# A change to a kernel

A Trainium2 kernel in raw Bass. Each change is traced through the code before it is run; then its result is given, and at the end why.

## The inputs

From the reference program:

~~~python
kernel_name = 'mk_adaln_ffn_d1_seqx_r8_1f7107'
~~~

The reference program's inputs, by name, type and shape:

~~~text
x: float32 [32, 32, 256]
itok_B_1_198: int32 [32]
L0_cond_weights: float32 [200, 32, 32]
L0_ffn_gate_w: float32 [256, 8]
L0_ffn_w1: float32 [8, 256, 1024]
L0_ffn_b1: float32 [8, 1024]
L0_ffn_w2: float32 [8, 1024, 256]
L0_ffn_b2: float32 [8, 256]
L0_ffn_wd: float32 [8, 256, 32]
L0_ffn_wu: float32 [8, 32, 256]
L0_ffn_sw1: float32 [256, 1024]
L0_ffn_sb1: float32 [1024]
L0_ffn_sw2: float32 [1024, 256]
L0_ffn_sb2: float32 [256]
L0_ffn_swd: float32 [256, 32]
L0_ffn_swu: float32 [32, 256]
~~~

## The kernel

This version passes the check below. Parts that the changes do not touch are left out, as marked.

~~~python
from contextlib import ExitStack
import concourse.bass as bass
from concourse import mybir
F32 = mybir.dt.float32
F32R = mybir.dt.float32r
BF16 = mybir.dt.bfloat16
I32 = mybir.dt.int32
U32 = mybir.dt.uint32
ALU = mybir.AluOpType
ACT = mybir.ActivationFunctionType
AX_X = mybir.AxisListType.X
P = 128
B, C, D = 32, 32, 256
T = B * C
NT = T // P
SPT = P // C
E, K = 8, 2
H = 4 * D
RANK = 32
CAP = int(T * 1.25 / E)
SLOTS = K * CAP
SHARED_SCALE = 0.2
KD = D // P
NF = H // P
HT = NF + 1
HALF = T // 2
HTILES = HALF // P
ROW = D + 4
VALUES = 3
ST = (SLOTS + P - 1) // P
ST_ROWS = [min(P, SLOTS - s * P) for s in range(ST)]
CHUNKS = 4
LATE_LO = 1
FC = H // CHUNKS
FT = NF // CHUNKS
FEW = 2 * P + P // 4
STEP = P // 8
COUNT_AT = 4
ROWS_FROM = E // 2
STEPS_AT = (2, 4)
SIZES = [FEW - STEP * sum(r >= s for s in STEPS_AT) for r in range(E)]
WARM_UP = 7
ACT_DIAG = 1
PAST_END = float(1 << 20)
N_BIAS1, N_SBIAS1 = E * NF, NF
N_BIAS = N_BIAS1 + N_SBIAS1
LOW = 3 * RANK
LOW_GATE = LOW + 2 * E
def build(nc, x, itok, cond_w, gate_w, w1, b1, w2, b2, wd, wu, sw1, sb1, sw2, sb2, swd, swu, out, slot_rows, cond_rows):
    with ExitStack() as ctx:
        def sb(name, shape, dt=F32):
            return ctx.enter_context(nc.sbuf_tensor(name, shape, dt))
        def bank(name):
            return ctx.enter_context(nc.psum_tensor(name, [P, 512], F32))
        def sem(name):
            return ctx.enter_context(nc.semaphore(name))
        hid_ps = [bank(f"hid_ps{i}") for i in range(3)]
        y_ps = [bank(f"y_ps{i}") for i in range(2)]
        turn_ps = [bank(f"turn_ps{i}") for i in range(2)]
        row_ps = bank("row_ps")
        ident = sb("ident", [P, P])
        before = sb("before", [P, P], BF16)
# ... lines 63 to 83 left out
        logits = sb("logits", [P, NT, E])
        expd = sb("expd", [P, NT, E])
# ... lines 86 to 105 left out
        slot_src = sb("slot_src", [P, E, ST], I32)
        gate_raw = sb("gate_raw", [P, KD, E])
        bias_rows = sb("bias_rows", [P, P])
        bias_t = sb("bias_t", [P, N_BIAS])
        less_high = sb("less_high", [P, 1])
        empty_row = sb("empty_row", [P, D])
        x_in = sb("x_in", [P, NT, D])
        cond_g = sb("cond_g", [B, C * C])
        cond_diag = sb("cond_diag", [P, NT, P])
        token_row = sb("token_row", [P, NT, D])
        base = sb("base", [P, NT, D])
        xct_h = sb("xct_h", [P, KD, T], F32R)
        xct_l = sb("xct_l", [P, KD, T], F32R)
# ... lines 119 to 130 left out
        w2_raw = sb("w2_raw", [P, NF, D])
# ... lines 132 to 134 left out
        wd_h = [sb(f"wd_h{i}", [P, KD, 3, RANK], F32R) for i in range(2)]
        wd_l = [sb(f"wd_l{i}", [P, KD, 3, RANK], F32R) for i in range(2)]
        w2_h = [sb(f"w2_h{i}", [P, NF, D], F32R) for i in range(2)]
        w2_l = [sb(f"w2_l{i}", [P, NF, D], F32R) for i in range(2)]
        wu_s = [sb(f"wu_s{i}", [P, D], F32R) for i in range(2)]
        gelu_f = sb("gelu_f", [P, 3, HALF])
        scores = gelu_f[0:2 * E, :, :].rearrange("p r n -> p (r n)")[:, 0:T]
        cond_t = gelu_f[0:C, :, :].rearrange("p r n -> p (r n)")[:, 0:C * B]
        hid_h = sb("hid_h", [P, NF, HALF], F32R)
        hid_l = sb("hid_l", [P, NF, HALF], F32R)
        low_s = sb("low_s", [P, HALF], F32R)
        itok_in = sem("itok_in")
        x_loaded = [sem(f"x_loaded{h}") for h in range(2)]
# ... lines 148 to 151 left out
        w2_in = sem("w2_in")
# ... lines 153 to 164 left out
        cond_turned = sem("cond_turned")
        diag_dve = sem("diag_dve")
        diag_act = sem("diag_act")
        xct_made = sem("xct_made")
        xct_hi = sem("xct_hi")
        xct_lo = sem("xct_lo")
        rows_made = sem("rows_made")
        rows_copied = sem("rows_copied")
        rows_zero = sem("rows_zero")
        low_ready = sem("low_ready")
        gate_hi = sem("gate_hi")
        gate_lo = sem("gate_lo")
        logits_made = sem("logits_made")
        scores_copied = sem("scores_copied")
        bias_turned = sem("bias_turned")
        bias_ready = sem("bias_ready")
        route = sem("route")
        centred = sem("centred")
        expd_made = sem("expd_made")
        chosen_made = sem("chosen_made")
# ... lines 185 to 200 left out
        w2_hi = sem("w2_hi")
        w2_lo = sem("w2_lo")
# ... lines 203 to 205 left out
        hid_gelu = sem("hid_gelu")
# ... lines 207 to 228 left out
        wd_v = wd.rearrange("e (k p) r -> e p k r", p=P)
        def hid_count(u, j):
            return u * HT + (j + 1)
        def hid_before(v):
            return v * HT
        def wd_pair(v, par):
            if v > 0:
                return wd_h[par][:, :, :, :], wd_l[par][:, :, :, :]
            return [w[:, :, 0:LOW].rearrange("p k (g r) -> p k g r", g=3) for w in (low_gate_h, low_gate_l)]
        def made_count(u, j):
            if u == 1 and j == 0:
                return 2
            return hid_count(u, j) + (1 if u == 0 and j > 0 else 0)
        def hid_ring(u):
            return hid_ps + [row_ps, y_ps[1]] if u == 0 else hid_ps
        def hid_bank(u, j):
            return turn_ps[1] if u == 1 and j == 0 else hid_ring(u)[j % len(hid_ring(u))]
        rows_bank = [y_ps[0], y_ps[1], row_ps]
        rows_tiles = [ST - 1] + list(range(ST - 1))
        TURNED_AT = 2
        def y_before(v):
            return 2 * HTILES + sum(KD if e < ROWS_FROM else ST for e in range(v - 2))
        block = ctx.enter_context(nc.Block())
        @block.sync
        def _(sp):
            at_rank = {}
            def load_first(v):
                if v == 1:
                    sp.wait_ge(order_known, 1)
                at_rank[v] = sp.value_load(order[0:1, v - 1:v], min_val=0, max_val=E - 1)
                e = at_rank[v]
                sp.wait_ge(w1_lo, v * CHUNKS)
                sp.dma_start(w1_raw[:, :, :], w1_v[e]).then_inc(w1_in, 16)
                sp.wait_ge(wd_lo, v)
                sp.dma_start(wd_raw[:, :, :], wd_v[e]).then_inc(wd_in, 16)
                sp.wait_ge(wu_lo, v)
                for g in range(3):
                    sp.dma_start(wu_raw[g * RANK:(g + 1) * RANK, :], wu[e]).then_inc(wu_in, 16)
                sp.dma_start(wu_raw[LOW:LOW + 2, :], b2[e].partition_broadcast(2)).then_inc(wu_in, 16)
            def load_second(v):
                sp.wait_ge(w2_lo, v * CHUNKS)
                sp.dma_start(w2_raw[:, :, :], w2_v[at_rank[v]]).then_inc(w2_in, 16)
            sp.dma_start(itok_col[:, :], itok.rearrange("(b a) -> b a", a=1)).then_inc(itok_in, 16)
            sp.dma_start(x_in[:, 0:HTILES, :], x_v[:, 0:HTILES, :]).then_inc(x_loaded[0], 16)
            sp.dma_start(gate_raw[:, :, :], gate_w.rearrange("(k p) e -> p k e", p=P)).then_inc(gate_in, 16)
            sp.dma_start(wd_raw[:, :, :], swd.rearrange("(k p) r -> p k r", p=P)).then_inc(wd_in, 16)
            sp.wait_ge(cond_in, 16)
            sp.dma_start(x_in[:, HTILES:NT, :], x_v[:, HTILES:NT, :]).then_inc(x_loaded[1], 16)
            sp.dma_start(w1_raw[:, :, H // 2:H], sw1_v[:, :, H // 2:H]).then_inc(w1b_in, 16)
            sp.dma_start(w2_raw[:, :, :], sw2.rearrange("(t p) f -> p t f", p=P)).then_inc(w2_in, 16)
            for g in range(3):
                sp.dma_start(wu_raw[g * RANK:(g + 1) * RANK, :], swu).then_inc(wu_in, 16)
            sp.wait_ge(rows_zero, 1)
            sp.dma_start(wu_raw[LOW:LOW + 2, :], sb2.partition_broadcast(2)).then_inc(wu_in, 16)
            for h in range(2):
                sp.wait_ge(rows_copied, (h + 1) * NT // 4)
                half = slice(h * HTILES, (h + 1) * HTILES)
                sp.dma_start(x_rows_v[:, half, :], token_row[:, half, :]).then_inc(x_rows_out[h], 16)
            load_first(1)
            load_second(1)
            sp.wait_ge(empty_made, 1)
            sp.dma_start(spare_v, empty_row[0:64, :].unsqueeze(1).to_broadcast([64, SLOTS // 64, D])).then_inc(spare_out, 16)
            for h in range(2):
                sp.wait_ge(base_done, (h + 1) * HTILES)
                sp.dma_start(out_v[:, h * HTILES:(h + 1) * HTILES, :],
                             base[:, h * HTILES:(h + 1) * HTILES, :]).then_inc(base_out, 16)
                if h == 0:
                    load_first(2)
                    load_second(2)
            for e in range(2, E):
                load_first(e + 1)
                load_second(e + 1)
            sp.wait_ge(spare_out, 16)
            sp.wait_ge(base_out, 32)
            sp.wait_ge(combined, 16 * ST * E)
        @block.gpsimd
        def _(pool):
# ... lines 306 to 334 left out
            def wd_hi_part(v, par):
                if v >= 2:
                    pool.wait_ge(hid_made, hid_before(v))
                pool.wait_ge(wd_in, 16 * (v + 1))
                pool.tensor_copy(wd_pair(v, par)[0], wd_raw[:, :, :].unsqueeze(2).to_broadcast(
                    [P, KD, 3, RANK])).then_inc(wd_hi, 1)
            def wu_hi_part(v, par):
                if v >= 2:
                    pool.wait_ge(y_made, y_before(v))
                pool.wait_ge(wu_in, 64 * (v + 1))
                pool.tensor_copy(wu_s[par][:, :], wu_raw[:, :]).then_inc(wu_hi, 1)
            def gather(e, par):
                if e >= 2:
                    pool.wait_ge(slots_turned, (e - 1) * KD)
                for s in range(ST):
                    n = ST_ROWS[s]
                    pool.indirect_dma_start(
                        out=slot_in[par][0:n, s, :], out_offset=None, in_=x_rows,
                        in_offset=bass.IndirectOffsetOnAxis(ap=slot_src[0:n, e, s:s + 1].bitcast(U32),
                                                            axis=0)).then_inc(slots_in[par], 16)
            def combine(e, par):
                pool.wait_ge(y_weighted, e * ST + 1)
                if e > 0:
                    pool.wait_ge(combined, e * (16 * ST))
                for i, s in enumerate(rows_tiles if e >= ROWS_FROM else range(ST)):
                    n = ST_ROWS[s]
                    if i > 0:
                        pool.wait_ge(y_weighted, e * ST + i + 1)
                    pool.indirect_dma_start(
                        out=out, out_offset=bass.IndirectOffsetOnAxis(ap=slot_tok[0:n, e, s:s + 1].bitcast(U32), axis=0),
                        in_=y_row[0:n, s, :], in_offset=None,
                        compute_op=ALU.add).then_inc(combined, 16)
            wd_hi_part(0, 0)
            wu_hi_part(0, 0)
            ranks = [0]
            def rank(ins):
                ranks[0] += 1
                ins.then_inc(ranking, 1)
                pool.wait_ge(ranking, ranks[0])
            def rank_experts():
# ... lines 375 to 409 left out
            def period(e, par, split=True):
                if split and e + 2 < E:
                    gather(e + 2, par)
                if split:
                    wd_hi_part(e + 2, par)
                    wu_hi_part(e + 2, par)
                if e == 1:
                    pool.wait_ge(base_out, 32)
                    pool.wait_ge(spare_out, 16)
                if e > 0:
                    combine(e - 1, 1 - par)
# ... lines 421 to 425 left out
        def _(act):
            act.dma_start(w1_raw[:, :, 0:H // 2], sw1_v[:, :, 0:H // 2]).then_inc(w1_in, 16)
            act.dma_start(bias_rows[0:N_BIAS1, :], b1.rearrange("e (t p) -> (e t) p", p=P)).then_inc(biases_in, 16)
            act.dma_start(bias_rows[N_BIAS1:N_BIAS1 + N_SBIAS1, :],
                          sb1.rearrange("(t p) -> t p", p=P)).then_inc(biases_in, 16)
            def w1_chunk(v, par, c):
                if c == 0:
                    act.wait_ge(w1_in, 16 * (v + 1))
                act.activation(w1_h[par][:, :, c * FC:(c + 1) * FC], w1_raw[:, :, c * FC:(c + 1) * FC],
                               ACT.Copy).then_inc(w1_hi, 1)
            def w2_chunk(v, par, c):
                if c == 0:
                    act.wait_ge(w2_in, 16 * (v + 1))
                    if v >= 2:
                        act.wait_ge(y_made, y_before(v))
                act.activation(w2_h[par][:, c * FT:(c + 1) * FT, :], w2_raw[:, c * FT:(c + 1) * FT, :],
                               ACT.Copy).then_inc(w2_hi, 1)
            act.wait_ge(gate_in, 16)
            act.activation(low_gate_h[:, :, LOW:LOW + E], gate_raw[:, :, :], ACT.Copy).then_inc(gate_hi, 1)
            for c in range(CHUNKS // 2):
                w1_chunk(0, 0, c)
            act.wait_ge(diag_zero, 1)
            act.wait_ge(cond_turned, 1)
            for g in range(SPT - ACT_DIAG, SPT):
                rows = slice(g * C, (g + 1) * C)
                act.activation(cond_diag[rows, :, rows], diag_v[:, g, :, :], ACT.Copy).then_inc(diag_act, 1)
            act.wait_ge(bias_turned, 1)
            act.activation(bias_t[:, :], row_ps[:, 0:N_BIAS], ACT.Copy).then_inc(bias_ready, 1)
            def xct_hi_half(h):
                for k in range(KD):
                    act.wait_ge(xct_made, h * KD + k + 1)
                    src = hid_ps[k] if h == 0 else turn_ps[k]
                    act.activation(xct_h[:, k, h * HALF:(h + 1) * HALF], src[:, :], ACT.Copy).then_inc(xct_hi, 1)
            row_banks = [y_ps[0], y_ps[1], row_ps, hid_ps[2]]
            def copy_rows(b):
                act.wait_ge(rows_made, b + 1)
                act.activation(token_row[:, 2 * b:2 * b + 2, :],
                               row_banks[b][:, :].rearrange("p (t f) -> p t f", t=2), ACT.Copy).then_inc(rows_copied, 1)
            xct_hi_half(0)
            act.wait_ge(w1b_in, 16)
            w1_chunk(0, 0, CHUNKS // 2)
            xct_hi_half(1)
            w1_chunk(0, 0, CHUNKS // 2 + 1)
            copy_rows(0)
            w2_chunk(0, 0, 0)
            copy_rows(1)
            w2_chunk(0, 0, 1)
            copy_rows(2)
            copy_rows(3)
            for c in range(CHUNKS // 2, CHUNKS):
                w2_chunk(0, 0, c)
            act.wait_ge(centred, 1)
            act.activation(expd[:, :, :], logits[:, :, :], ACT.Exp).then_inc(expd_made, 1)
            def gelu_tile(u, j, n, bias):
                act.wait_ge(hid_made, made_count(u, j))
                if u == 1 and j == 0:
                    act.wait_ge(y_made, HTILES)
                if u == 0 and j < 3:
                    pass
                else:
                    act.wait_ge(hid_split, hid_count(u, j) - 3)
                src = hid_bank(u, j)
                if j == 0:
                    act.activation(gelu_f[2 * RANK:3 * RANK, 0, 0:n], src[2 * RANK:3 * RANK, 0:n], ACT.Gelu)
                    act.activation(low_s[0:LOW, 0:n], src[0:LOW, 0:n], ACT.Gelu).then_inc(hid_gelu, 1)
                else:
                    act.activation(gelu_f[:, j % 3, 0:n], src[:, 0:n], ACT.Gelu, bias=bias(j - 1))
                    act.activation(hid_h[:, j - 1, 0:n], src[:, 0:n], ACT.Gelu, bias=bias(j - 1)).then_inc(hid_gelu, 1)
            def slots_hi_part():
                for k in range(KD):
                    act.activation(xs_h[:, k, :], turn_ps[k][:, 0:SLOTS], ACT.Copy).then_inc(slots_hi, 1)
            shared_bias = lambda f: bias_t[:, N_BIAS1 + f:N_BIAS1 + f + 1]
            for j in range(HT):
                gelu_tile(0, j, HALF, shared_bias)
                if j == COUNT_AT:
                    act.wait_ge(pos_made, 1)
                    act.activation(used_raw[:, :, :], turn_ps[0][:, NT * K * E:(NT + 1) * K * E].rearrange(
                        "p (k e) -> p k e", k=K), ACT.Copy).then_inc(used_copied, 1)
            for j in range(HT):
                gelu_tile(1, j, HALF, shared_bias)
                if j % 2 == 1:
                    w1_chunk(1, 1, j // 2)
            for c in range(CHUNKS):
                w2_chunk(1, 1, c)
            act.wait_ge(slots_turned, KD)
            slots_hi_part()
            act.wait_ge(bias_sorted, 1)
            def period(e, par, split=True):
                for j in range(HT):
                    gelu_tile(e + 2, j, SLOTS, lambda f: bias_s[:, e, f:f + 1])
                if split:
                    for c in range(CHUNKS):
                        w1_chunk(e + 2, par, c)
                        if c == 1:
                            act.wait_ge(slots_turned, e * KD + 2 * KD)
                            slots_hi_part()
                    for c in range(CHUNKS):
                        w2_chunk(e + 2, par, c)
                for m in range(KD if e < ROWS_FROM else 0):
                    act.wait_ge(y_made, 2 * HTILES + (e * KD + (m + 1)))
                    act.activation(y_t[:, m, :], y_ps[m][:, 0:SLOTS], ACT.Copy).then_inc(y_copied, 1)
            period(0, 0)
            for e in range(1, E - 1):
                period(e, e % 2)
            period(7, 1, split=False)
        @block.vector
        def _(dve):
            dve.memset(wu_raw[LOW:P, :], 0.0).then_inc(rows_zero, 1)
            dve.memset(cond_diag[:, :, :], 0.0).then_inc(diag_zero, 1)
            dve.memset(less_high[:, :], 0.0)
            dve.memset(low_s[LOW:P, :].bitcast(F32), 0.0).then_inc(low_ready, 1)
            dve.wait_ge(low_ready, 1)
            dve.memset(less_high[RANK:2 * RANK, :], -1.0)
            dve.memset(less_high[LOW:LOW + 1, :], -1.0)
# ... lines 540 to 543 left out
            dve.tensor_tensor(low_gate_h[:, :, LOW + E:LOW_GATE], gate_raw[:, :, :],
                              low_gate_h[:, :, LOW:LOW + E].bitcast(F32), ALU.subtract).then_inc(gate_lo, 1)
            def w1_chunk(c, par, v):
                dve.wait_ge(w1_hi, v * CHUNKS + c + 1)
                cols = slice(c * FC, (c + 1) * FC)
                dve.tensor_tensor(w1_l[par][:, :, cols], w1_raw[:, :, cols], w1_h[par][:, :, cols].bitcast(F32),
                                  ALU.subtract).then_inc(w1_lo, 1)
            def w2_chunk(c, par, v):
                dve.wait_ge(w2_hi, v * CHUNKS + c + 1)
                rows = slice(c * FT, (c + 1) * FT)
                dve.tensor_tensor(w2_l[par][:, rows, :], w2_raw[:, rows, :], w2_h[par][:, rows, :].bitcast(F32),
                                  ALU.subtract).then_inc(w2_lo, 1)
            def wd_part(par, v):
                dve.wait_ge(wd_hi, v + 1)
                hi, lo = wd_pair(v, par)
                dve.tensor_tensor(lo, wd_raw[:, :, :].unsqueeze(2).to_broadcast([P, KD, 3, RANK]), hi.bitcast(F32),
                                  ALU.subtract).then_inc(wd_lo, 1)
            def wu_part(par, v):
                dve.wait_ge(wu_hi, v + 1)
                dve.wait_ge(low_ready, 2)
                dve.scalar_tensor_tensor(out=wu_s[par][:, :], in0=wu_s[par][:, :].bitcast(F32), scalar=less_high[:, 0:1],
                                         in1=wu_raw[:, :], op0=ALU.mult, op1=ALU.add).then_inc(wu_lo, 1)
            def split_tile(u, j, n):
                dve.wait_ge(hid_gelu, hid_count(u, j))
                if j == 0:
                    lo = slice(2 * RANK, 3 * RANK)
                    dve.tensor_tensor(low_s[lo, 0:n], gelu_f[lo, 0, 0:n], low_s[lo, 0:n].bitcast(F32),
                                      ALU.subtract).then_inc(hid_split, 1)
                else:
                    dve.tensor_tensor(hid_l[:, j - 1, 0:n], gelu_f[:, j % 3, 0:n], hid_h[:, j - 1, 0:n].bitcast(F32),
                                      ALU.subtract).then_inc(hid_split, 1)
# ... lines 575 to 583 left out
            def xct_lo_half(h):
                for k in range(KD):
                    dve.wait_ge(xct_hi, h * KD + k + 1)
                    src = hid_ps[k] if h == 0 else turn_ps[k]
                    cols = slice(h * HALF, (h + 1) * HALF)
                    dve.tensor_tensor(xct_l[:, k, cols], src[:, :], xct_h[:, k, cols].bitcast(F32),
                                      ALU.subtract).then_inc(xct_lo, 1)
            def copy_scores(h):
                dve.wait_ge(hid_made, made_count(h, 0))
                dve.tensor_copy(scores[:, h * HALF:(h + 1) * HALF], hid_bank(h, 0)[LOW:LOW_GATE, :]).then_inc(scores_copied, 1)
            xct_lo_half(0)
            w1_chunk(CHUNKS // 2, 0, 0)
            xct_lo_half(1)
            copy_scores(0)
            w1_chunk(CHUNKS // 2 + 1, 0, 0)
            copy_scores(1)
            for c in range(CHUNKS // 2):
                w2_chunk(c, 0, 0)
            steps = [0]
            def step(ins):
                steps[0] += 1
                ins.then_inc(route, 1)
                dve.wait_ge(route, steps[0])
            def over_e(ap):
                return ap.unsqueeze(2).to_broadcast([P, NT, E])
# ... lines 609 to 611 left out
            step(dve.tensor_reduce(top[:, :], logits[:, :, :], AX_X, ALU.max))
            dve.tensor_tensor(logits[:, :, :], logits[:, :, :], over_e(top[:, :]), ALU.subtract).then_inc(centred, 1)
            def choose(k):
                if k == 0:
                    dve.wait_ge(expd_made, 1)
                    step(dve.tensor_reduce(denom[:, :], expd[:, :, :], AX_X, ALU.add))
                    step(dve.reciprocal(denom[:, :], denom[:, :]))
                    dve.wait_ge(consts, 11)
                else:
                    step(dve.scalar_tensor_tensor(out=expd[:, :, :], in0=chosen[:, :, 0, :], scalar=-4.0,
                                                  in1=expd[:, :, :], op0=ALU.mult, op1=ALU.add))
                step(dve.tensor_reduce(top[:, :], expd[:, :, :], AX_X, ALU.max))
                step(dve.tensor_tensor(is_top[:, :, :], expd[:, :, :], over_e(top[:, :]), ALU.is_equal))
                step(dve.tensor_tensor(is_top[:, :, :], is_top[:, :, :], rank_of[:, :, :], ALU.mult))
                step(dve.tensor_reduce(best[:, :], is_top[:, :, :], AX_X, ALU.max))
                step(dve.tensor_tensor(chosen[:, :, k, :], rank_of[:, :, :], over_e(best[:, :]), ALU.is_equal))
                step(dve.tensor_tensor(weight[:, :, k], top[:, :], denom[:, :], ALU.mult))
            def make_values():
                dve.engine_nop().then_inc(chosen_made, 1)
                step(dve.tensor_copy(values[:, :, :, 1].bitcast(F32R), weight[:, :, :]))
                step(dve.tensor_tensor(values[:, :, :, 2], weight[:, :, :], values[:, :, :, 1], ALU.subtract))
            def place_tokens():
                dve.wait_ge(pos_made, 1)
                step(dve.tensor_scalar(used[:, :, :], turn_ps[0][:, NT * K * E:(NT + 1) * K * E].rearrange(
                    "p (k e) -> p k e", k=K), float(CAP), None, ALU.min))
                step(dve.tensor_tensor(is_top[:, :, :], used[:, 0:1, :].to_broadcast([P, NT, E]),
                                       chosen[:, :, 1, :], ALU.mult))
                step(dve.tensor_reduce(best[:, :], is_top[:, :, :], AX_X, ALU.add))
                step(dve.tensor_tensor(picked[:, :, :, :],
                                       turn_ps[0][:, 0:NT * K * E].rearrange("p (t k e) -> p t k e", t=NT, k=K),
                                       chosen[:, :, :, :], ALU.mult))
                step(dve.tensor_reduce(pos[:, :, :], picked[:, :, :, :], AX_X, ALU.add))
                step(dve.tensor_scalar(slot_f[:, :, :], pos[:, :, :], float(CAP), PAST_END, ALU.is_ge, ALU.mult))
                step(dve.tensor_tensor(pos[:, :, 1], pos[:, :, 1], best[:, :], ALU.add))
                step(dve.tensor_tensor(slot_of[:, :, :], pos[:, :, :], slot_f[:, :, :], ALU.add))
                step(dve.tensor_scalar(tile_past[:, :, :], slot_of[:, :, :], float(P), None, ALU.is_ge))
                step(dve.scalar_tensor_tensor(out=tile_of[:, :, :], in0=slot_of[:, :, :], scalar=float(2 * P),
                                              in1=tile_past[:, :, :], op0=ALU.is_ge, op1=ALU.add))
                dve.scalar_tensor_tensor(out=place_of[:, :, :], in0=tile_of[:, :, :], scalar=-float(P),
                                         in1=slot_of[:, :, :], op0=ALU.mult, op1=ALU.add).then_inc(places_known, 1)
# ... lines 652 to 664 left out
            def value_tokens():
                for k in range(K):
                    dve.tensor_tensor(key_values[k],
                                      keyed[:, :, k, :, :].rearrange("p t e s -> p t (e s)").unsqueeze(2).to_broadcast(
                                          [P, NT, VALUES, E * ST]),
                                      values[:, :, k, :].unsqueeze(3).to_broadcast([P, NT, VALUES, E * ST]),
                                      ALU.mult).then_inc(keyed_made, 1)
                step(dve.tensor_tensor(used_by[:, :], used[:, 0, :], used[:, 1, :], ALU.add))
                for i in range(len(STEPS_AT)):
                    step(dve.tensor_tensor(used_by[:, :], used_by[:, :], steps_down[:, i, :], ALU.add))
                dve.tensor_reduce(most_used[:, :], used_by[:, :], AX_X, ALU.max).then_inc(used_known, 1)
            def sort_biases():
                picks = y_t[:, :, :].rearrange("p k n -> p (k n)")[:, 0:E * NF * E].rearrange("p (r f e) -> p r f e", r=E, f=NF)
                dve.tensor_tensor(picks, bias_t[:, 0:N_BIAS1].rearrange("p (e f) -> p f e", e=E).unsqueeze(1).to_broadcast(
                    [P, E, NF, E]), has_rank[:, :, :].unsqueeze(2).to_broadcast([P, E, NF, E]), ALU.mult).then_inc(bias_picked, 1)
                dve.wait_ge(bias_picked, 1)
                dve.tensor_reduce(bias_s[:, :, :], picks, AX_X, ALU.add).then_inc(bias_sorted, 1)
            def side_data():
                dve.wait_ge(map_made, 1)
                turned = turn_ps[1][:, 0:VALUES * E * ST].rearrange("p (v e s) -> p v e s", v=VALUES, e=E)
                token = turned[:, 0, :, :]
                dve.tensor_scalar(slot_src[:, :, :], token, -1.0, 0.0, ALU.add, ALU.max)
                dve.tensor_scalar(slot_free[:, :, :], token, 0.0, None, ALU.is_equal).then_inc(side_math, 1)
                dve.tensor_copy(slot_w[:, :, :], turned[:, 1, :, :]).then_inc(side_math, 1)
                dve.wait_ge(side_math, 2)
                dve.tensor_tensor(slot_row[:, :, :], slot_free[:, :, :], spare_row[:, :, :], ALU.mult).then_inc(side_math, 1)
                dve.tensor_tensor(slot_w[:, :, :], slot_w[:, :, :], turned[:, 2, :, :], ALU.add)
                dve.wait_ge(side_math, 3)
                dve.scalar_tensor_tensor(out=slot_tok[:, :, :], in0=token, scalar=-1.0, in1=slot_row[:, :, :],
                                         op0=ALU.add, op1=ALU.add).then_inc(slots_sided, 1)
            def shared_row(t):
                dve.wait_ge(y_made, t + 1)
                dve.scalar_tensor_tensor(out=base[:, t, :], in0=y_ps[t % 2][:, 0:D], scalar=SHARED_SCALE,
                                         in1=x_in[:, t, :], op0=ALU.mult, op1=ALU.add).then_inc(base_done, 1)
            def slots_lo_part(e):
                for k in range(KD):
                    dve.wait_ge(slots_hi, e * KD + (k + 1))
                    dve.tensor_tensor(xs_l[:, k, :], turn_ps[k][:, 0:SLOTS], xs_h[:, k, :].bitcast(F32),
                                      ALU.subtract).then_inc(slots_lo, 1)
            def weigh_rows(e, par):
                if e > 0:
                    dve.wait_ge(combined, e * (16 * ST))
                dve.wait_ge(slots_sided, 1)
                for s in range(ST):
                    n = ST_ROWS[s]
                    dve.wait_ge(y_turned, e * ST + (1 if s == 0 else ST))
                    src = y_ps[0][0:n, 0:D] if s == 0 else row_ps[0:n, (s - 1) * D:s * D]
                    dve.tensor_scalar(y_row[0:n, s, :], src, slot_w[0:n, e, s:s + 1], None,
                                      ALU.mult).then_inc(y_weighted, 1)
            def weigh_made(e):
                dve.wait_ge(combined, e * (16 * ST))
                dve.wait_ge(slots_sided, 1)
                for i, s in enumerate(rows_tiles):
                    n = ST_ROWS[s]
                    dve.wait_ge(y_made, y_before(e + 2) + (i + 1))
                    dve.tensor_scalar(y_row[0:n, s, :], rows_bank[s][0:n, 0:D], slot_w[0:n, e, s:s + 1], None,
                                      ALU.mult).then_inc(y_weighted, 1)
            choose(0)
            choose(1)
            make_values()
            for j in range(HT):
                split_tile(0, j, HALF)
                if j == 0:
                    wu_part(0, 0)
                if j == 2 or j == 3:
                    w2_chunk(CHUNKS // 2 + j - 2, 0, 0)
            place_tokens()
            for t in range(HTILES):
                shared_row(t)
                if t == 0:
                    key_tokens()
                if t == 1:
                    value_tokens()
            for j in range(HT):
                split_tile(1, j, HALF)
                if j % 2 == 1:
                    w1_chunk(j // 2, 1, 1)
                if j == 5:
                    side_data()
                if j == 6:
                    wd_part(1, 1)
                    wu_part(1, 1)
            for t in range(HTILES, NT):
                shared_row(t)
                if t == HTILES:
                    w2_chunk(0, 1, 1)
# ... lines 751 to 756 left out
            w2_chunk(3, 1, 1)
            def period(e, par, rows=True, split=True):
                if e == E - 1:
                    weigh_made(e - 1)
                for j in range(HT):
                    split_tile(e + 2, j, SLOTS)
                    if rows and j == 3 and e < E - 1:
                        if e - 1 < ROWS_FROM:
                            weigh_rows(e - 1, 1 - par)
                        else:
                            weigh_made(e - 1)
                    if rows and 2 <= j < LATE_LO + 2 and e < E - 1:
                        w2_chunk(CHUNKS - LATE_LO - 2 + j, 1 - par, e + 1)
                    if e == E - 1 and 1 <= j <= CHUNKS:
                        w2_chunk(j - 1, 1 - par, e + 1)
                if split:
                    for c in range(CHUNKS):
                        w1_chunk(c, par, e + 2)
                        if c == 1:
                            wd_part(par, e + 2)
                            wu_part(par, e + 2)
                            slots_lo_part(e + 1)
                    for c in range(CHUNKS - LATE_LO if e + 2 < E else 0):
                        w2_chunk(c, par, e + 2)
# ... lines 781 to 786 left out
        def _(pe):
            def three(out_ap, l_h, l_l, r_h, r_l, start, stop):
                pe.matmul(out_ap, l_h, r_h, start=start, stop=False)
                pe.matmul(out_ap, l_h, r_l, start=False, stop=False)
                return pe.matmul(out_ap, l_l, r_h, start=False, stop=stop)
# ... lines 792 to 796 left out
            pe.wait_ge(biases_in, 32)
            pe.transpose(row_ps[:, 0:N_BIAS], bias_rows[0:N_BIAS, :], ident[0:N_BIAS, 0:N_BIAS]).then_inc(bias_turned, 1)
            for h in range(2):
                pe.wait_ge(diag_dve, SPT - ACT_DIAG)
                pe.wait_ge(diag_act, ACT_DIAG)
                pe.wait_ge(x_loaded[h], 16)
                for k in range(KD):
                    dst = hid_ps[k] if h == 0 else turn_ps[k]
                    for t in range(HTILES):
                        ins = pe.matmul(dst[:, t * P:(t + 1) * P], x_in[:, h * HTILES + t, k * P:(k + 1) * P],
                                        cond_diag[:, h * HTILES + t, :], start=True, stop=True)
                    ins.then_inc(xct_made, 1)
            def make_rows(b):
                for t in (2 * b, 2 * b + 1):
                    ins = pe.matmul(row_banks[b][:, (t % 2) * D:(t % 2 + 1) * D], cond_diag[:, t, :], x_in[:, t, :],
                                    start=True, stop=True)
                ins.then_inc(rows_made, 1)
            def gate_tokens():
                pe.wait_ge(scores_copied, 2)
                for t in range(NT):
                    ins = pe.transpose(turn_ps[0][:, t * 2 * E:(t + 1) * 2 * E], scores[:, t * P:(t + 1) * P],
                                       ident[0:2 * E, 0:2 * E])
                ins.then_inc(logits_made, 1)
            pe.wait_ge(bias_ready, 1)
            row_banks = [y_ps[0], y_ps[1], row_ps, hid_ps[2]]
            def count_before():
                pe.wait_ge(chosen_made, 1)
                flat = chosen[:, :, :, :].rearrange("p t k e -> p (t k e)")
                w = K * E
                for s in range(NT, 0, -1):
                    pe.matmul(turn_ps[0][:, s * w:(NT + 1) * w], ones[:, :], flat[:, 0:(NT + 1 - s) * w],
                              start=(s == NT), stop=False, skip_group_check=True)
                ins = pe.matmul(turn_ps[0][:, 0:NT * w], before[:, :], flat, start=False, stop=True,
                                skip_group_check=True)
                ins.then_inc(pos_made, 1)
            def hidden(u, j, par, v, x_h, x_l, cols, n):
                if j > 0 and (j - 1) % FT == 0:
                    pe.wait_ge(w1_lo, v * CHUNKS + ((j - 1) // FT + 1))
                if j == 0:
                    pe.wait_ge(wd_lo, v + 1)
                if u < 2 and j == 0:
                    pe.wait_ge(gate_lo, 1)
                    pe.wait_ge(xct_lo, (u + 1) * KD)
                elif u > 0 or j >= len(hid_ring(0)):
                    pe.wait_ge(hid_gelu, hid_count(u, j) - len(hid_ring(u)))
                m = P if j > 0 else LOW if u > 1 else LOW_GATE
                dst = hid_bank(u, j)[0:m, 0:n]
                for k in range(KD):
                    if j == 0 and u < 2:
                        l_h, l_l = low_gate_h[:, k, :], low_gate_l[:, k, :]
                    elif j == 0:
                        l_h, l_l = (w[:, k, :, :].rearrange("p g r -> p (g r)") for w in (wd_h[par], wd_l[par]))
                    else:
                        l_h, l_l = (w[:, k, (j - 1) * P:j * P] for w in (w1_h[par], w1_l[par]))
                    ins = three(dst, l_h, l_l, x_h[:, k, cols], x_l[:, k, cols], k == 0, k == KD - 1)
                ins.then_inc(hid_made, 1)
            def shared_out(h, t):
                n = h * HTILES + t
                if t == 0:
                    pe.wait_ge(w2_lo, CHUNKS)
                    pe.wait_ge(wu_lo, 1)
                    pe.wait_ge(hid_split, h * HT + 1)
                if n >= 2:
                    pe.wait_ge(base_done, n - 1)
                else:
                    pe.wait_ge(rows_copied, NT // 2)
                dst = y_ps[n % 2][:, 0:D]
                cols = slice(t * P, (t + 1) * P)
                pe.matmul(dst, low_s[:, cols], wu_s[0][:, :], start=True, stop=False)
                for f in range(NF):
                    if t == 0:
                        pe.wait_ge(hid_split, h * HT + (f + 2))
                    ins = three(dst, hid_h[:, f, cols], hid_l[:, f, cols], w2_h[0][:, f, :], w2_l[0][:, f, :],
                                False, f == NF - 1)
                ins.then_inc(y_made, 1)
            def expert_out(e, m, par, size):
                v = e + 1
                if m == 0:
                    pe.wait_ge(w2_lo, v * CHUNKS + CHUNKS)
                    pe.wait_ge(wu_lo, v + 1)
                    if e == 0:
                        pe.wait_ge(base_done, 2 * HTILES)
                    else:
                        pe.wait_ge(y_weighted, e * ST)
# ... lines 881 to 911 left out
            def turn_slots(e, par, tiles):
                pe.wait_ge(slots_in[par], (e // 2 + 1) * 16 * ST)
                if e == 0:
                    pe.wait_ge(consts, 11)
                    pe.wait_ge(slots_sided, 1)
                else:
                    pe.wait_ge(slots_lo, e * KD)
                for k in range(KD):
                    for s in range(tiles):
                        ins = pe.transpose(turn_ps[k][:, s * P:(s + 1) * P], slot_in[par][:, s, k * P:(k + 1) * P],
                                           ident[:, :])
                    ins.then_inc(slots_turned, 1)
            def turn_results(e):
# ... lines 925 to 927 left out
                for m in range(KD):
                    if m > 0:
                        pe.wait_ge(y_copied, e * KD + (m + 1))
                    for s in range(ST):
# ... lines 932 to 935 left out
                        if m == KD - 1:
                            ins.then_inc(y_turned, 1)
            def map_slots():
                pe.wait_ge(keyed_made, K)
                for k in range(K):
                    for t in range(NT):
                        pe.wait_ge(at_place_made, k * NT + t + 1)
                        ins = pe.matmul(turn_ps[1][:, 0:VALUES * E * ST], at_place[:, t, k, :],
                                        key_values[k][:, t, :, :].rearrange("p v g -> p (v g)"),
                                        start=(k == 0 and t == 0), stop=(k == K - 1 and t == NT - 1))
                ins.then_inc(map_made, 1)
            half_cols = [slice(h * HALF, (h + 1) * HALF) for h in range(2)]
            hidden(0, 0, 0, 0, xct_h, xct_l, half_cols[0], HALF)
            make_rows(0)
            hidden(1, 0, 0, 0, xct_h, xct_l, half_cols[1], HALF)
            make_rows(1)
            gate_tokens()
            make_rows(2)
            make_rows(3)
            for h in range(2):
                cols = half_cols[h]
                for j in range(1, HT):
                    if h == 0 and j == 2:
                        pe.wait_ge(rows_copied, NT // 2)
                    hidden(h, j, 0, 0, xct_h, xct_l, cols, HALF)
                    if h == 0 and j == COUNT_AT:
                        count_before()
                    if h == 1 and j == 5:
                        map_slots()
                for t in range(HTILES):
                    shared_out(h, t)
                    if h == 1 and t == 1:
                        turn_slots(0, 0, ST)
            def experts(sizes):
                for e, size in enumerate(sizes):
                    other = (e + 1) % 2
# ... lines 972 to 989 left out
_INS = ["x", "itok_B_1_198", "L0_cond_weights", "L0_ffn_gate_w", "L0_ffn_w1", "L0_ffn_b1", "L0_ffn_w2", "L0_ffn_b2",
        "L0_ffn_wd", "L0_ffn_wu", "L0_ffn_sw1", "L0_ffn_sb1", "L0_ffn_sw2", "L0_ffn_sb2", "L0_ffn_swd", "L0_ffn_swu"]
def kernel(**inputs):
# ... lines 993 to 997 left out
    for name in _INS:
        a = np.ascontiguousarray(inputs[name])
        arrays[f"in_{name}"] = a
        args.append(nc.dram_tensor(f"in_{name}", a.shape, mybir.dt.from_np(a.dtype), kind="ExternalInput").ap())
    out = nc.dram_tensor("out_rows", (T + SLOTS, D), F32, kind="ExternalOutput").ap()
    slot_rows = nc.dram_tensor("slot_rows", (E * SLOTS, ROW), F32, kind="Internal").ap()
    cond_rows = nc.dram_tensor("cond_rows", (B, C * C), F32, kind="Internal").ap()
# ... lines 1005 to 1008 left out
~~~

## The check

Each version is built for the chip and then run in the instruction-level simulator with its race detector on. The run must end, and the outputs must be finite and agree with the reference within bounds. A version can fail by a data race, a semaphore race, a deadlock, NaN or inf, wrong values, a read of memory that it has not written, or a refusal by the build. The simulator fills memory that was never written with NaN and refuses most reads of bytes that still belong to an earlier tile.

## Change 1, to the kernel above

~~~diff
--- before.py
+++ after.py
@@ -35,7 +35,9 @@
 FT = NF // CHUNKS
 FEW = 2 * P + P // 4
 STEP = P // 8
-COUNT_AT = 4
+COUNT_AT = 7
+EXP_AT = 2
+MAP_AT = 6
 ROWS_FROM = E // 2
 STEPS_AT = (2, 4)
 SIZES = [FEW - STEP * sum(r >= s for s in STEPS_AT) for r in range(E)]
@@ -109,6 +111,7 @@
         bias_t = sb("bias_t", [P, N_BIAS])
         less_high = sb("less_high", [P, 1])
         empty_row = sb("empty_row", [P, D])
+        warm_act = sb("warm_act", [P, 1])
         x_in = sb("x_in", [P, NT, D])
         cond_g = sb("cond_g", [B, C * C])
         cond_diag = sb("cond_diag", [P, NT, P])
@@ -138,7 +141,8 @@
         w2_l = [sb(f"w2_l{i}", [P, NF, D], F32R) for i in range(2)]
         wu_s = [sb(f"wu_s{i}", [P, D], F32R) for i in range(2)]
         gelu_f = sb("gelu_f", [P, 3, HALF])
-        scores = gelu_f[0:2 * E, :, :].rearrange("p r n -> p (r n)")[:, 0:T]
+        scores = token_row[0:2 * E, :, :].rearrange("p t f -> p (t f)")[:, 0:T]
+        xct_f = base[:, :, :].rearrange("p t f -> p (t f)").rearrange("p (k n) -> p k n", k=KD)
         cond_t = gelu_f[0:C, :, :].rearrange("p r n -> p (r n)")[:, 0:C * B]
         hid_h = sb("hid_h", [P, NF, HALF], F32R)
         hid_l = sb("hid_l", [P, NF, HALF], F32R)
@@ -168,6 +172,7 @@
         xct_made = sem("xct_made")
         xct_hi = sem("xct_hi")
         xct_lo = sem("xct_lo")
+        xct_summed = sem("xct_summed")
         rows_made = sem("rows_made")
         rows_copied = sem("rows_copied")
         rows_zero = sem("rows_zero")
@@ -240,9 +245,10 @@
                 return 2
             return hid_count(u, j) + (1 if u == 0 and j > 0 else 0)
         def hid_ring(u):
-            return hid_ps + [row_ps, y_ps[1]] if u == 0 else hid_ps
+            return hid_ps + [row_ps, y_ps[1], y_ps[0]] if u == 0 else hid_ps
         def hid_bank(u, j):
             return turn_ps[1] if u == 1 and j == 0 else hid_ring(u)[j % len(hid_ring(u))]
+        token_bank = [row_ps] + hid_ps
         rows_bank = [y_ps[0], y_ps[1], row_ps]
         rows_tiles = [ST - 1] + list(range(ST - 1))
         TURNED_AT = 2
@@ -365,6 +371,16 @@
                         in_=y_row[0:n, s, :], in_offset=None,
                         compute_op=ALU.add).then_inc(combined, 16)
             wd_hi_part(0, 0)
+            for h in range(2):
+                cols = slice(h * HALF, (h + 1) * HALF)
+                for k in range(KD):
+                    pool.wait_ge(xct_lo, h * KD + k + 1)
+                    pool.tensor_tensor(xct_f[:, k, cols], xct_h[:, k, cols].bitcast(F32), xct_l[:, k, cols].bitcast(F32),
+                                       ALU.add).then_inc(xct_summed, 1)
+            pool.wait_ge(w2_in, 16)
+            for c in range(CHUNKS):
+                pool.tensor_copy(w2_h[0][:, c * FT:(c + 1) * FT, :],
+                                 w2_raw[:, c * FT:(c + 1) * FT, :]).then_inc(w2_hi, 1)
             wu_hi_part(0, 0)
             ranks = [0]
             def rank(ins):
@@ -440,6 +456,7 @@
                         act.wait_ge(y_made, y_before(v))
                 act.activation(w2_h[par][:, c * FT:(c + 1) * FT, :], w2_raw[:, c * FT:(c + 1) * FT, :],
                                ACT.Copy).then_inc(w2_hi, 1)
+            act.activation(warm_act[:, :], warm_act[:, :], ACT.Gelu)
             act.wait_ge(gate_in, 16)
             act.activation(low_gate_h[:, :, LOW:LOW + E], gate_raw[:, :, :], ACT.Copy).then_inc(gate_hi, 1)
             for c in range(CHUNKS // 2):
@@ -456,26 +473,15 @@
                     act.wait_ge(xct_made, h * KD + k + 1)
                     src = hid_ps[k] if h == 0 else turn_ps[k]
                     act.activation(xct_h[:, k, h * HALF:(h + 1) * HALF], src[:, :], ACT.Copy).then_inc(xct_hi, 1)
-            row_banks = [y_ps[0], y_ps[1], row_ps, hid_ps[2]]
             def copy_rows(b):
                 act.wait_ge(rows_made, b + 1)
                 act.activation(token_row[:, 2 * b:2 * b + 2, :],
-                               row_banks[b][:, :].rearrange("p (t f) -> p t f", t=2), ACT.Copy).then_inc(rows_copied, 1)
+                               token_bank[b][:, :].rearrange("p (t f) -> p t f", t=2), ACT.Copy).then_inc(rows_copied, 1)
             xct_hi_half(0)
             act.wait_ge(w1b_in, 16)
             w1_chunk(0, 0, CHUNKS // 2)
             xct_hi_half(1)
             w1_chunk(0, 0, CHUNKS // 2 + 1)
-            copy_rows(0)
-            w2_chunk(0, 0, 0)
-            copy_rows(1)
-            w2_chunk(0, 0, 1)
-            copy_rows(2)
-            copy_rows(3)
-            for c in range(CHUNKS // 2, CHUNKS):
-                w2_chunk(0, 0, c)
-            act.wait_ge(centred, 1)
-            act.activation(expd[:, :, :], logits[:, :, :], ACT.Exp).then_inc(expd_made, 1)
             def gelu_tile(u, j, n, bias):
                 act.wait_ge(hid_made, made_count(u, j))
                 if u == 1 and j == 0:
@@ -497,14 +503,19 @@
             shared_bias = lambda f: bias_t[:, N_BIAS1 + f:N_BIAS1 + f + 1]
             for j in range(HT):
                 gelu_tile(0, j, HALF, shared_bias)
+                if j == EXP_AT:
+                    act.wait_ge(centred, 1)
+                    act.activation(expd[:, :, :], logits[:, :, :], ACT.Exp).then_inc(expd_made, 1)
                 if j == COUNT_AT:
                     act.wait_ge(pos_made, 1)
                     act.activation(used_raw[:, :, :], turn_ps[0][:, NT * K * E:(NT + 1) * K * E].rearrange(
                         "p (k e) -> p k e", k=K), ACT.Copy).then_inc(used_copied, 1)
+            for b in range(NT // 2):
+                copy_rows(b)
             for j in range(HT):
                 gelu_tile(1, j, HALF, shared_bias)
-                if j % 2 == 1:
-                    w1_chunk(1, 1, j // 2)
+                if j >= HT - CHUNKS:
+                    w1_chunk(1, 1, j - (HT - CHUNKS))
             for c in range(CHUNKS):
                 w2_chunk(1, 1, c)
             act.wait_ge(slots_turned, KD)
@@ -597,8 +608,8 @@
             copy_scores(0)
             w1_chunk(CHUNKS // 2 + 1, 0, 0)
             copy_scores(1)
-            for c in range(CHUNKS // 2):
-                w2_chunk(c, 0, 0)
+            split_tile(0, 0, HALF)
+            split_tile(0, 1, HALF)
             steps = [0]
             def step(ins):
                 steps[0] += 1
@@ -627,7 +638,6 @@
                 step(dve.tensor_tensor(chosen[:, :, k, :], rank_of[:, :, :], over_e(best[:, :]), ALU.is_equal))
                 step(dve.tensor_tensor(weight[:, :, k], top[:, :], denom[:, :], ALU.mult))
             def make_values():
-                dve.engine_nop().then_inc(chosen_made, 1)
                 step(dve.tensor_copy(values[:, :, :, 1].bitcast(F32R), weight[:, :, :]))
                 step(dve.tensor_tensor(values[:, :, :, 2], weight[:, :, :], values[:, :, :, 1], ALU.subtract))
             def place_tokens():
@@ -719,15 +729,18 @@
                     dve.wait_ge(y_made, y_before(e + 2) + (i + 1))
                     dve.tensor_scalar(y_row[0:n, s, :], rows_bank[s][0:n, 0:D], slot_w[0:n, e, s:s + 1], None,
                                       ALU.mult).then_inc(y_weighted, 1)
+            split_tile(0, 2, HALF)
             choose(0)
+            split_tile(0, 3, HALF)
             choose(1)
+            dve.engine_nop().then_inc(chosen_made, 1)
+            split_tile(0, 4, HALF)
             make_values()
-            for j in range(HT):
+            wu_part(0, 0)
+            for j in range(5, HT):
                 split_tile(0, j, HALF)
-                if j == 0:
-                    wu_part(0, 0)
-                if j == 2 or j == 3:
-                    w2_chunk(CHUNKS // 2 + j - 2, 0, 0)
+            for c in range(CHUNKS):
+                w2_chunk(c, 0, 0)
             place_tokens()
             for t in range(HTILES):
                 shared_row(t)
@@ -737,11 +750,11 @@
                     value_tokens()
             for j in range(HT):
                 split_tile(1, j, HALF)
-                if j % 2 == 1:
-                    w1_chunk(j // 2, 1, 1)
-                if j == 5:
+                if j >= HT - CHUNKS:
+                    w1_chunk(j - (HT - CHUNKS), 1, 1)
+                if j == MAP_AT:
                     side_data()
-                if j == 6:
+                if j == MAP_AT + 1:
                     wd_part(1, 1)
                     wu_part(1, 1)
             for t in range(HTILES, NT):
@@ -807,9 +820,13 @@
                                         cond_diag[:, h * HTILES + t, :], start=True, stop=True)
                     ins.then_inc(xct_made, 1)
             def make_rows(b):
+                pe.wait_ge(xct_summed, KD * (b * 2 // HTILES + 1))
+                last = HT - NT // 2 + b
+                pe.wait_ge(hid_gelu, hid_count(0, 3 if b == 0 else last))
                 for t in (2 * b, 2 * b + 1):
-                    ins = pe.matmul(row_banks[b][:, (t % 2) * D:(t % 2 + 1) * D], cond_diag[:, t, :], x_in[:, t, :],
-                                    start=True, stop=True)
+                    for k in range(KD):
+                        ins = pe.transpose(token_bank[b][:, (t % 2) * D + k * P:(t % 2) * D + (k + 1) * P],
+                                           xct_f[:, k, t * P:(t + 1) * P], ident[:, :])
                 ins.then_inc(rows_made, 1)
             def gate_tokens():
                 pe.wait_ge(scores_copied, 2)
@@ -818,7 +835,6 @@
                                        ident[0:2 * E, 0:2 * E])
                 ins.then_inc(logits_made, 1)
             pe.wait_ge(bias_ready, 1)
-            row_banks = [y_ps[0], y_ps[1], row_ps, hid_ps[2]]
             def count_before():
                 pe.wait_ge(chosen_made, 1)
                 flat = chosen[:, :, :, :].rearrange("p t k e -> p (t k e)")
@@ -853,17 +869,16 @@
             def shared_out(h, t):
                 n = h * HTILES + t
                 if t == 0:
-                    pe.wait_ge(w2_lo, CHUNKS)
                     pe.wait_ge(wu_lo, 1)
                     pe.wait_ge(hid_split, h * HT + 1)
                 if n >= 2:
                     pe.wait_ge(base_done, n - 1)
-                else:
-                    pe.wait_ge(rows_copied, NT // 2)
                 dst = y_ps[n % 2][:, 0:D]
                 cols = slice(t * P, (t + 1) * P)
                 pe.matmul(dst, low_s[:, cols], wu_s[0][:, :], start=True, stop=False)
                 for f in range(NF):
+                    if n == 0 and f % FT == 0:
+                        pe.wait_ge(w2_lo, f // FT + 1)
                     if t == 0:
                         pe.wait_ge(hid_split, h * HT + (f + 2))
                     ins = three(dst, hid_h[:, f, cols], hid_l[:, f, cols], w2_h[0][:, f, :], w2_l[0][:, f, :],
@@ -946,22 +961,22 @@
                 ins.then_inc(map_made, 1)
             half_cols = [slice(h * HALF, (h + 1) * HALF) for h in range(2)]
             hidden(0, 0, 0, 0, xct_h, xct_l, half_cols[0], HALF)
-            make_rows(0)
             hidden(1, 0, 0, 0, xct_h, xct_l, half_cols[1], HALF)
-            make_rows(1)
-            gate_tokens()
-            make_rows(2)
-            make_rows(3)
             for h in range(2):
                 cols = half_cols[h]
                 for j in range(1, HT):
-                    if h == 0 and j == 2:
+                    if h == 1 and j == 1:
                         pe.wait_ge(rows_copied, NT // 2)
                     hidden(h, j, 0, 0, xct_h, xct_l, cols, HALF)
+                    if h == 0 and j == 1:
+                        gate_tokens()
                     if h == 0 and j == COUNT_AT:
                         count_before()
-                    if h == 1 and j == 5:
+                    if h == 1 and j == MAP_AT:
                         map_slots()
+                if h == 0:
+                    for b in range(NT // 2):
+                        make_rows(b)
                 for t in range(HTILES):
                     shared_out(h, t)
                     if h == 1 and t == 1:
~~~

### Trace

1. Hunks in order.
   - Constants: COUNT_AT 4→7; new EXP_AT=2 and MAP_AT=6.
   - Buffers: new `warm_act` [P,1]. `scores` becomes a view of `token_row`, and new `xct_f` is a view of `base`.
   - New semaphore `xct_summed`. `hid_ring(0)` gains `y_ps[0]`. New `token_bank = [row_ps] + hid_ps`.
   - Pool: sums xct_h+xct_l into `xct_f`, and copies sw2 into `w2_h[0]` with four `w2_hi` increments.
   - ACT: adds a Gelu on `warm_act`; v=0 `w2_chunk` calls removed; Exp moves after tile 2; `copy_rows` moves after the tiles; w1 chunks of v=1 move to j=5..8.
   - DVE: splits interleave with `choose`; `chosen_made` comes earlier; the w2 chunks of v=0 come after the splits; side_data moves to j=6 and wd/wu to j=7.
   - PE: `make_rows` transposes `xct_f` after half 0; `shared_out` waits for w2_lo per chunk; gate_tokens comes after hidden(0,1); map_slots at j=6.

2. Ring of six banks, HT=9. Tiles of u=0: 0→hid_ps0, 1→hid_ps1, 2→hid_ps2, 3→row_ps, 4→y_ps1, 5→y_ps0, 6→hid_ps0, 7→hid_ps1, 8→hid_ps2. Is a bank rewritten before it is read? Tile 6 waits `hid_gelu` ≥ 7−6=1, tile 7 ≥2, tile 8 ≥3, which are the Gelus of tiles 0, 1 and 2. DVE also reads hid_ps0 in `copy_scores(0)`; PE passed `scores_copied` ≥ 2 in gate_tokens after tile 1, so tile 6 follows. Tile 3 in row_ps follows `bias_ready`. The bank order holds.

3. `make_rows`. `xct_summed` targets are 2, 2, 4, 4 for b=0..3. `last` = 5+b. b=0 uses row_ps and waits hid_gelu ≥4 (tile 3). b=1 uses hid_ps0 and waits ≥7 (tile 6), b=2 ≥8 (tile 7 in hid_ps1), b=3 ≥9 (tile 8 in hid_ps2). Each matches the last tile of its bank. The columns (t%2)·256+k·128 tile the 512-column bank exactly. xct is x_inᵀ·cond_diag, so its transpose is cond_diagᵀ·x_in, the old value up to the h+l rounding.

4. After that, shared_out writes y_ps0 and y_ps1 without the removed `rows_copied` wait. Tiles 5 and 4 lived there, and hid_gelu ≥9 was already passed in make_rows(3). hidden(1,1) waits `rows_copied` ≥4, covering the three hid_ps banks; row_ps is covered too.

5. Alias `scores`/`token_row`: DVE writes 16 partitions × 1024 columns, PE reads them in gate_tokens, and ACT's copy_rows overwrites after `rows_made`. The Trainium skill's TensorE page states that matmuls complete in program order, so `rows_made` implies the gate transposes ended. Alias `xct_f`/`base`: Pool writes, PE reads in make_rows, and `shared_row` writes base after `y_made` ≥1, which comes from a later matmul. Closed by `dve.wait_ge(y_made, t + 1)`.

6. Does any wait cycle arise?
   - DVE: splits 0 and 1 need tiles 0 and 1, which need w1_lo 1; all four v=0 chunks precede. Then logits and `centred`.
   - ACT: Gelu 2, then `centred`, then Exp. Gelu 3 needs hid_split 1, Gelu 6 needs 4, Gelu 7 needs 5; split 4 runs after `chosen_made`, before `make_values`.
   - PE: count_before after hidden(0,7) needs only `chosen_made`.
   - ACT: after Gelu 7 it waits `pos_made`, then Gelu 8 needs hid_split 6. DVE reaches split 5 after `wu_part`, which needs Pool's wu copy. Pool needs xct_lo 4, w2_in 16, wu_in 64, all loaded early.
   - make_rows(3) needs Gelu 8. No cycle among the printed lines.

7. `w2_hi` now has two incrementers: Pool 1..4 and ACT from 5. Can an ACT increment meet a v=0 wait? ACT's w2_chunk(1,1,0) waits `w2_in` ≥32; SP issues that load after `w2_lo` ≥4, which follows DVE's waits to 4. Ordered, so no mixing. The same `w2_lo` wait protects `w2_raw`.

8. `turn_ps[0]`: ACT copies used_raw after Gelu 7, DVE's place_tokens reads the same bank after split 8, which needs Gelu 8 behind that copy on ACT. The PSUM page of the Trainium skill says ACT and DVE reads of one bank collide; here they are ordered. map_slots writes turn_ps[1] after hidden(1,6), which waited hid_gelu ≥13, past Gelu(1,0)=10. side_data at j=6 waits map_made, which PE reaches with split(1,6) not depending on it.

9. v=1 loops: ACT w1 chunks 0..3 at j=5..8 match DVE `w1_chunk(j - (HT - CHUNKS), 1, 1)`. `dve.wait_ge(w1_hi, v * CHUNKS + c + 1)` gives 5..8. Consistent. key_tokens and rank_experts are partly left out and are not judged.

10. New operand legality: Pool tensor_tensor and tensor_copy touch only SBUF, writing F32 and F32R; the latter form is already used by `wd_hi_part`. Transposes take F32 input into F32 PSUM.

11. The new name `warm_act`: who writes it before the first read? The added lines naming it are the allocation and `act.activation(warm_act[:, :], warm_act[:, :], ACT.Gelu)`. No memset or DMA for it is added, and the left-out lines are unchanged from a version where the name did not exist, so they cannot write it. The allocation gives bytes only. The activation therefore reads 128 fp32 values that nothing wrote, right after ACT issues its three DMAs and before any wait. `out = func(scale * in + bias)`, as the ScalarE page of the Trainium skill puts it, consumes `in`, so the bytes are really read. They hold the simulator's NaN fill, and NaN goes back into `warm_act`.

12. Does the value spread? Nothing else reads `warm_act`, so outputs stay untouched. The fault is the read itself, which the check lists.

13. Weighing: banks, aliases, semaphores and order closed on the printed lines. The one fault is certain on every schedule and is met first on ACT: a read of never-written SBUF by the warm-up Gelu. It could be reported as NaN on the way, or be tolerated since the result is unused; the cause is an unwritten read, and that is the forecast.

Verdict before the run: it reads memory that it has not written, or goes out of bounds (chance of passing: 13 in 100).

### Result

The version read memory that it had not written, or went out of bounds.

~~~text
RuntimeError: Attempt to read data for sbuf tensor warm_act (id: 57) accessed memory that's uninitialized
~~~

## Trying a fix

Step 11 found this fault. The message's sbuf tensor `warm_act` (id: 57) is the input of the added Gelu. The repair here supplies a producer and an ordered wait: a DVE memset counted by its own semaphore, so the early Gelu stays.

~~~diff
--- before.py
+++ after.py
@@ -174,4 +174,5 @@
         xct_lo = sem("xct_lo")
         xct_summed = sem("xct_summed")
+        warm_zero = sem("warm_zero")
         rows_made = sem("rows_made")
         rows_copied = sem("rows_copied")
@@ -457,4 +458,5 @@
                 act.activation(w2_h[par][:, c * FT:(c + 1) * FT, :], w2_raw[:, c * FT:(c + 1) * FT, :],
                                ACT.Copy).then_inc(w2_hi, 1)
+            act.wait_ge(warm_zero, 1)
             act.activation(warm_act[:, :], warm_act[:, :], ACT.Gelu)
             act.wait_ge(gate_in, 16)
@@ -542,4 +544,5 @@
         @block.vector
         def _(dve):
+            dve.memset(warm_act[:, :], 0.0).then_inc(warm_zero, 1)
             dve.memset(wu_raw[LOW:P, :], 0.0).then_inc(rows_zero, 1)
             dve.memset(cond_diag[:, :, :], 0.0).then_inc(diag_zero, 1)
~~~

The memset writes all 128 values and waits for nothing, and ACT reads them only after `warm_zero` reaches 1, so the read is of written bytes and no wait cycle is added. The patch costs one semaphore and no SBUF. The remaining risk is a second fault in the large reordering that the early stop hid, such as an alias of `token_row` or `base` used in left-out lines. The printed waits close, so a pass is more likely. Chance of passing: 80 in 100.

The patched version passed the check.

The pass confirms that `warm_act` was the fault and that the added wait closes no cycle; it also clears the forecast's worry about a second fault hidden behind the early stop, as far as this check sees, for the patched version was not run on a chip. The patch cures the read: the whole tile is written first. It gives up only the Gelu's start without a wait on DVE.

## Why change 1 failed

The rule, from the stated check, is that an activation such as this Gelu may not read bytes that nothing has written, even when its result is unused. Before the change no such tile existed, and the first printed ACT activation stood behind `act.wait_ge(gate_in, 16)`.

A chip would not be harmed by the values: no printed line reads the warm-up's result, so stale bytes reach no output. The Gelu is likely there to bring its activation table in early.

The trace in hindsight. The forecast before the run was right. Step 11 decided it: it asked who writes the new buffer before its first read. Step 1's "`chosen_made` comes earlier" is loose: its `engine_nop` still follows `choose(1)` directly, as before, and now stands behind splits 0 to 3. Step 11's last clause did not come about: the run stopped at the read, so no NaN was written back. The recounts agree: tiles 6, 7 and 8 wait for 1, 2 and 3; `make_rows` waits for 4, 7, 8 and 9; `hidden(1,6)` waits for 13; `w1_hi` runs 5 to 8.

The result settles step 13's doubt whether the read would show as NaN or be tolerated: it was refused outright. The patched version's pass fits steps 2 to 10, which found no further fault. Step 9 left `key_tokens` and `rank_experts` unjudged, being partly left out. Step 11 relied on left-out lines being untouched by the diff.

To carry over. When a change adds an instruction that reads a newly allocated buffer, a dummy warm-up included, check that something writes the bytes it reads first and that the write is ordered before the read, here by a semaphore, even if the result is never used.
